# A change to a kernel

A Trainium2 kernel in raw Bass. Each change is traced through the code before it is run; then its result is given, and at the end why.

## The inputs

From the reference program:

~~~python
kernel_name = 'mk_hybrid_d1_jaxref_r4_aa5c6a'
~~~

The reference program's inputs, by name, type and shape:

~~~text
L0_attn_a_x: float32 [4, 1024, 256]
L0_attn_a_M_init: float32 [256, 256]
L0_attn_a_eta_w: float32 [256]
L0_attn_a_eta_b: float32 [1]
L0_attn_a_alpha_w: float32 [256]
L0_attn_a_alpha_b: float32 [1]
L0_attn_a_gate_w: float32 [256]
L0_attn_a_gate_b: float32 [1]
L0_attn_a_vg_w1: float32 [256, 256]
L0_attn_a_vg_w2: float32 [256, 256]
L0_attn_b_Wqkv: float32 [768, 256]
L0_attn_b_bqkv: float32 [768]
L0_attn_b_Wo: float32 [256, 256]
L0_attn_b_bo: float32 [256]
L0_ffn_gate_w: float32 [8, 256]
L0_ffn_w_gate: float32 [8, 256, 352]
L0_ffn_w_up: float32 [8, 256, 352]
L0_ffn_w_down: float32 [8, 352, 256]
L0_ffn_sw_gate: float32 [256, 352]
L0_ffn_sw_up: float32 [256, 352]
L0_ffn_sw_down: float32 [352, 256]
L0_ffn_shared_gate_w: float32 [1, 256]
~~~

## The kernel

This version passes the check below. Parts that the changes do not touch are left out, as marked.

~~~python
import concourse.bass as bass
from concourse import mybir
from contextlib import ExitStack
F32 = mybir.dt.float32
I32 = mybir.dt.int32
U32 = mybir.dt.uint32
BF16 = mybir.dt.bfloat16
ALU = mybir.AluOpType
ACT = mybir.ActivationFunctionType
AX = mybir.AxisListType
P = 128
B, S, D = 4, 1024, 256
TOKENS = B * S
NT = TOKENS // P
KD = D // P
E, TOPK, I = 8, 2, 352
SHARED = E
IP = -(-I // P) * P
KI = IP // P
NBT = (TOKENS * TOPK) // P + E
NB = NBT - 1
XW = D + 16
SRC = 6
AHEAD = 4
LOOK = 8
BESIDE = (TOKENS // P - LOOK) // LOOK
NA = LOOK + 16
PIECE = 8
GU = 2 * I
NS = NT + NB
EPS = 1e-5
def new_semaphore(nc, sems, name):
    sems.append(nc.alloc_semaphore(name))
    return sems[-1]
# ... lines 35 to 41 stand in the diff
    with ctx:
        sb = lambda n, s, d=F32: ctx.enter_context(nc.sbuf_tensor(f"{tag}_{n}", s, d))
# ... lines 44 to 53 stand in the diff
        yb = [row() for u in range(2)]
        mv = sb("mv", [P, NT, 2])
        rstd = sb("rstd", [P, NT])
        eps = sb("eps", [P, 1])
        lg = sb("lg", [P, NT, E + 1])
        EX = NT - LOOK
        extra_T = [row().rearrange("p (k t) -> p k t", k=KD) for u in range(2)]
# ... lines 61 to 63 left out
        iotab = sb("iotab", [1, NBT])
        one256 = sb("one256", [P, NT * E])
        choices = lambda: row().rearrange("p (t e) -> p t e", e=E)
        eq = choices()
        pk = [choices() for k in range(TOPK)]
        mx = [sb(f"mx{k}", [P, NT]) for k in range(TOPK)]
# ... lines 70 to 72 left out
        cw = sb("cw", [P, NT, XW - D])
        pick = sb("pick", [P, NBT, TOPK]); y_weight = sb("y_weight", [P, NBT])
        sg = sb("sg", [P, NT])
# ... lines 76 to 84 left out
        base = sb("base", [P, E])
        CH = TOPK * NT
        pos = sb("pos", [P, CH], I32); part_i = sb("part_i", [P, CH], I32)
        pos_p = sb("pos_p", [P, CH], BF16); pos_j = sb("pos_j", [P, CH], BF16)
        posf = sb("posf", [P, CH])
# ... lines 90 to 100 stand in the diff
        bexi = sb("bexi", [1, NBT], I32)
        ps = [ctx.enter_context(nc.psum_tensor(f"{tag}_ps{i}", [P, 512], F32)) for i in range(8)]
        psT, psH, psG, psU, psD = ps[0], ps[1], ps[2:4], ps[4:6], ps[6]
        psL = ps[7]
        psR = (ps[7][:, 0:NT * E], ps[7][:, NT * E:2 * NT * E])
        psI = ps[7][:, 0:2 * NBT]
# ... lines 107 to 110 left out
        bex_done = sem("bex_done"); slots_ready = sem("slots_ready"); inv_ready = sem("inv_ready"); inv_done = sem("inv_done")
        xn_stored = [sem(f"xn_stored{u}") for u in range(SRC)]
        due = sem("due")
        src_ready = sem("src_ready")
        src_loaded = [sem(f"src_loaded{u}") for u in range(SRC)]
        T_done = sem("T_done"); srcT_ready = sem("srcT_ready")
        g_done = sem("g_done"); u_done = sem("u_done"); silu_done = sem("silu_done")
        hid_ready = sem("hid_ready"); hT_done = sem("hT_done"); hidT_ready = sem("hidT_ready")
# ... lines 119 to 129 stand in the diff
        runs = []
        n = 0
        while n < NS:
            k, width = kind(n), UNROLL[kind(n)]
            like = n
            while NA <= n < LAST and like + 2 < NS and kind(n - 3) == kind(like + 2) == k:
                like += 1
            times = (like - n) // width
# ... lines 138 to 177 stand in the diff
                           allow_small_or_imprecise_dtypes=True)
            nc.gpsimd.iota(iotab[:, :], [[1, NBT]], base=0, channel_multiplier=0,
                           allow_small_or_imprecise_dtypes=True)
            nc.gpsimd.memset(one256[:, :], 1.0)
            nc.gpsimd.memset(upper[:, :], 1.0).then_inc(ones_set, 1)
            pool.wait_ge(ones_set, 1)
            nc.gpsimd.affine_select(out=upper[:, :], in_=upper[:, :], compare_op=ALU.is_gt, fill=0.0,
                                    base=0, pattern=[[1, P]], channel_multiplier=-1).then_inc(consts_done, 1)
            nc.gpsimd.iota(iota_p[:, :], [[1, P]], base=0, channel_multiplier=0, allow_small_or_imprecise_dtypes=True)
# ... lines 187 to 193 stand in the diff
                if j >= SRC:
                    pool.wait_ge(y_sent[u], j // SRC * 16)
                    pool.sem_inc(due, 1)
                nc.gpsimd.indirect_dma_start(
                    out=src[u][:, :], out_offset=None, in_=xn_d,
                    in_offset=bass.IndirectOffsetOnAxis(ap=slots_i[:, j, 0:1].bitcast(U32), axis=0)
# ... lines 200 to 213 stand in the diff
            pool.wait_ge(cw_stored, 16)
            for j in range(AHEAD):
                if j < 2:
                    pool.wait_ge(T_done, NA - 1 + j)
                fetch(j)
            for j in range(NB):
# ... lines 220 to 230 stand in the diff
            act.wait_ge(var_done, 1)
            nc.scalar.activation(rstd[:, :], mv[:, :, 1], ACT.Sqrt, bias=eps[:, :]).then_inc(std_done, 1)
            nc.scalar.preload_act_table(ACT.Silu)
# ... lines 234 to 239 left out
            def gates_out():
                act.wait_ge(lg_ready, 1)
                nc.scalar.activation(half_gate[:, LOOK:], lg[:, LOOK:, E], ACT.Tanh, scale=0.5).then_inc(sg_all, 1)
            def source_out(n, u):
                act.wait_ge(T_done, n + 1)
                nc.scalar.copy(srcT[u][:, :, :].rearrange("p k t -> p (k t)"), psT[:, 0:D]).then_inc(srcT_ready, 1)
# ... lines 246 to 254 left out
            def y_out(n, s, sent=None):
                act.wait_ge(d_done, n + 1)
                if sent is not None:
                    act.wait_ge(y_sent[(s - 2) % SRC], sent)
                nc.scalar.activation(yb[s % 2][:, :], psD[:, 0:D], ACT.Copy, scale=y_weight[:, bass.ds(n - NA, 1)]).then_inc(y_ready, 1)
# ... lines 260 to 262 left out
            def step(n, n0, u, k, i=0):
                here = n0 + u
                look = k == "shared" and n < LOOK
# ... lines 266 to 269 left out
                if 0 <= here - LOOK - 6 < CH // PIECE:
                    lanes(here - LOOK - 6)
                silu_step(n, (n0 + u) % 2)
# ... lines 273 to 275 left out
                if n0 + u + 1 < NS:
                    source_out(n + 1, (n0 + u + 1) % 2)
                if look:
                    extra_out(n * BESIDE + 2)
                if here == LOOK + 1:
# ... lines 281 to 297 left out
        def _(dve):
# ... lines 299 to 311 left out
            def extra(x):
# ... lines 313 to 315 left out
                normalise(2 + x % 4, LOOK + x).then_inc(x_src, 1)
# ... lines 317 to 331 left out
            def choice_weights():
# ... lines 333 to 335 left out
                last.then_inc(cw_ready, 1)
            def choose(k):
                over_e = lambda v: v[:, :, None].to_broadcast([P, NT, E])
                index = iota8[:, None, :].to_broadcast([P, NT, E])
                at = lg[:, :, 0:E] if k == 0 else lg2[:, :, :]
# ... lines 341 to 359 left out
            def counts():
                dve.wait_ge(rank_done, 1)
                flat = lambda v: v[:, :, :].rearrange("p e t -> p (e t)")
# ... lines 363 to 376 left out
                nc.vector.tensor_tensor_scan(bend[:, :], one256[:, 0:E], nblk[:, :], 0.0, ALU.mult, ALU.add)
                dve.drain()
                nc.vector.tensor_tensor(base[:, :], bend[:, :], nblk[:, :], ALU.subtract)
                dve.drain()
                nc.vector.scalar_tensor_tensor(base[:, :], base[:, :], float(P), exc[:, :, 0], ALU.mult, ALU.subtract)
                dve.drain()
            def positions():
                nc.vector.tensor_tensor(slot[:, :, :], exc[:, :, :],
                                        base[:, :, None].to_broadcast([P, E, NT]), ALU.add)
                dve.drain()
                nc.vector.tensor_tensor(slot[:, :, :], slot[:, :, :], by_e(psR[0]), ALU.add)
                dve.drain()
                for k in range(TOPK):
                    nc.vector.tensor_tensor(eq[:, :, :], pk[k][:, :, :], slot[:, :, :].rearrange("p e t -> p t e"), ALU.mult)
                    dve.drain()
                    nc.vector.tensor_reduce(posf[:, k * NT:(k + 1) * NT], eq[:, :, :], AX.X, ALU.add)
# ... lines 393 to 401 left out
            def one_hots(i):
# ... lines 403 to 408 left out
                nc.vector.tensor_tensor(hot_j[:, :, :], iota_j[:, None, :].to_broadcast([P, PIECE, NBT]),
                                        over(pos_j, NBT), ALU.is_equal).then_inc(hot_ready, 1)
# ... lines 411 to 413 left out
                nc.vector.tensor_tensor(hot_id[i % 2][:, :, 0, :], hot_j[:, :, :], over(tile1, NBT), ALU.mult)
                dve.drain().then_inc(inv_ready, 1)
            def slots():
                dve.wait_ge(inv_done, CH // PIECE)
                of_tile, of_lane = psI[:, 0:NBT], psI[:, NBT:2 * NBT]
                nc.vector.tensor_scalar(empty[:, :], of_tile, 0.0, None, ALU.is_equal)
                nc.vector.tensor_scalar(pick[:, :, 1], of_tile, float(NT), None, ALU.is_gt)
                nc.vector.tensor_scalar(place[:, :], of_tile, -1.0, None, ALU.add)
                dve.drain()
                nc.vector.scalar_tensor_tensor(place[:, :], of_lane, float(NT), place[:, :], ALU.mult, ALU.add)
                nc.vector.tensor_scalar(pick[:, :, 0], pick[:, :, 1], -1.0, 1.0, ALU.mult, ALU.add)
# ... lines 425 to 432 stand in the diff
                dve.drain()
                nc.vector.tensor_reduce(bex[:, :], ble[:, :, :], AX.X, ALU.add)
                dve.drain()
                nc.vector.tensor_scalar(bexi[:, :], bex[:, :], float(E - 1), None, ALU.min).then_inc(bex_done, 1)
            def weight_of(n, u):
                mine = pick[:, bass.ds(n - NA, 1), :].rearrange("p a k -> p (a k)")
                nc.vector.scalar_tensor_tensor(mine, src[u][:, D:D + TOPK], 1.0, mine, ALU.mult, ALU.mult,
                                               accum_out=y_weight[:, bass.ds(n - NA, 1)])
            def hidden(n, u, routed=None):
                dve.wait_ge(u_done, n + 1)
                if routed is not None:
                    weight_of(n, routed)
                dve.wait_ge(silu_done, n + 1)
                nc.vector.tensor_tensor(hid[u][:, 0:I], silu[u][:, :], psU[u][:, 0:I], ALU.mult).then_inc(hid_ready, 1)
            def add_shared(n, u, t):
# ... lines 448 to 456 stand in the diff
                dve.wait_ge(T_done, n - 1)
                if isinstance(n, int) and 2 <= n < LOOK + 2:
                    dve.wait_ge(xn_stored[u], n // 2 * 16)
                normalise(u, t).then_inc(src_ready, 1)
            def step(n, n0, u, k, between=None):
                ahead, here = n0 + u + 2, n0 + u
                if kind(ahead) == "shared":
                    source(n + 2, here % 2, n + 2)
                if k == "shared" and n < LOOK:
                    gate_of(n)
                if k == "shared" and n < LOOK:
                    for x in range(n * BESIDE + 4, min(n * BESIDE + 4 + BESIDE, EX)):
                        extra(x)
                if here + 1 < NS:
                    hidden(n + 1, (here + 1) % 2, buffer(here + 1, 0, "routed") if kind(here + 1) == "routed" else None)
                if between is not None:
                    between()
                if k == "shared":
# ... lines 475 to 481 left out
            finding = {LOOK: choose_first, LOOK + 1: lambda: choose(1), LOOK + 2: counts, LOOK + 3: positions,
                       FOUND - 1: block_experts, FOUND: slots}
            for n in range(NA):
                i = n - LOOK - 4
                if i == 0:
                    choice_weights()
                step(n, n, 0, "shared", finding.get(n, (lambda: one_hots(i)) if 0 <= i < CH // PIECE else None))
            for n0, times, k in runs:
                if k == "routed":
                    if times:
                        with dve.Fori(0, times) as i:
                            for u in range(UNROLL[k]):
# ... lines 494 to 520 stand in the diff
                for k in range(KD):
                    last = nc.tensor.transpose(bank[:, k * P:(k + 1) * P], src[u][:, k * P:(k + 1) * P], ident[:, :])
                return last
            def extra_in(x):
# ... lines 525 to 531 left out
            def extra_logits(x):
                pe.wait_ge(x_srcT, x + 1)
                for k in range(KD):
                    last = nc.tensor.matmul(psL[:, x * (E + 1):(x + 1) * (E + 1)], extra_T[x % 2][:, k, :],
                                            W["gate_up"][:, k, (E + 1) * GU:], start=(k == 0), stop=(k == KD - 1))
                if x == EX - 1:
                    last.then_inc(l_lg, 1)
            def ranks():
                pe.wait_ge(chosen, 2)
                flat = both[:, :, :].rearrange("p t e -> p (t e)")
                nc.tensor.matmul(psR[0], upper[:, :], flat, start=True, stop=True)
                nc.tensor.matmul(psR[1], ones[:, :], flat, start=True, stop=True).then_inc(rank_done, 1)
# ... lines 544 to 547 left out
                    last = nc.tensor.matmul(psI, hot_p[i % 2][:, c, :], hot_id[i % 2][:, c, :, :].rearrange("p a j -> p (a j)"),
                                            start=(i == 0 and c == 0), stop=(i == CH // PIECE - 1 and c == PIECE - 1))
                last.then_inc(inv_done, 1)
            def rows_in(n, b, k, loaded):
                if k == "routed":
                    pe.wait_ge(src_loaded[b], loaded)
                elif k == "late":
                    pe.wait_ge(late_loaded[b], 16 * ((n - LAST) // SRC + 1))
                else:
                    pe.wait_ge(src_ready, n + 1)
                if not (isinstance(n, int) and n == 0):
                    pe.wait_ge(srcT_ready, n)
                if isinstance(n, int) and 0 < n <= LOOK:
                    pe.wait_ge(x_srcT, (n - 1) * BESIDE + 2)
                transpose_rows(psT, b).then_inc(T_done, 1)
            def gate_up(n, u, e):
                pe.wait_ge(srcT_ready, n + 1)
                if not (isinstance(n, int) and n < 2):
                    pe.wait_ge(hid_ready, n - 1)
                if isinstance(n, int) and 2 <= n < LOOK + 2:
                    pe.wait_ge(sg_done, n - 1)
                shared = isinstance(e, int) and e == SHARED
                look = isinstance(n, int) and n < LOOK
                for half, (bank, done) in enumerate(((psG, g_done), (psU, u_done))):
                    first = I * (1 - half) if shared else I * half
                    width = I + E + 1 if look and half == 0 else I
                    for k in range(KD):
                        last = nc.tensor.matmul(bank[u][:, 0:width], srcT[u][:, k, :],
                                                W["gate_up"][:, k, bass.ds(e * GU + first, width)],
# ... lines 577 to 582 left out
            def hidden_T(n, u):
                pe.wait_ge(hid_ready, n + 1)
                if not (isinstance(n, int) and n == 0):
                    pe.wait_ge(hidT_ready, n)
                for k in range(KI):
                    last = nc.tensor.transpose(psH[:, k * P:(k + 1) * P], hid[u][:, k * P:(k + 1) * P], ident[:, :])
                last.then_inc(hT_done, 1)
            def down(n, u, e, before):
                pe.wait_ge(hidT_ready, n + 1)
                if before == "shared":
                    pe.wait_ge(d_used, n)
                elif before == "routed":
                    pe.wait_ge(y_ready, n - NA)
                elif before == "late":
                    pe.wait_ge(d_used, n - NB)
                for k in range(KI):
                    last = nc.tensor.matmul(psD[:, 0:D], hidT[u][:, k, :], W["down"][:, k, e, :],
                                            start=(k == 0), stop=(k == KI - 1))
                last.then_inc(d_done, 1)
            def expert(n, k):
                if k != "routed":
                    return SHARED
                return pe.value_load(bexi[0:1, bass.ds(n - NA, 1)], min_val=0, max_val=E - 1)
            def step(n, n0, u, k, i=0, known=None, more=False):
                here = n0 + u
                here_e, before_e = known if known is not None else (expert(n, k), None)
# ... lines 609 to 635 left out
            pe.wait_ge(weights_loaded[0], weights_loaded[1])
# ... lines 637 to 658 left out
def memory_phase(nc, tag, X, x_loaded, stats, ident, ones, work, m0T, w1T, w2T, weights_loaded, rates_w, rates_b, gate_w, gate_b, later_loads):
# ... lines 660 to 662 left out
    with ctx:
        sb = lambda n, s, d=F32: ctx.enter_context(nc.sbuf_tensor(f"{tag}_{n}", s, d))
        sem = lambda n: new_semaphore(nc, sems, f"{tag}_{n}")
        xT = sb("xT", [P, KD, NC, B, XC])
        km = sb("km", [P, KD, ROWS + 2])
        flat = work[:, :, :].rearrange("p t d -> p (t d)")
# ... lines 669 to 700 left out
        ps = [ctx.enter_context(nc.psum_tensor(f"{tag}_ps{i}", [P, 512], F32)) for i in range(8)]
# ... lines 702 to 722 left out
        def _(pool):
# ... lines 724 to 733 left out
            nc.gpsimd.affine_select(out=esel[:, 0, :], in_=esel[:, 0, :], compare_op=ALU.is_equal, fill=0.0,
                                    base=0, pattern=[[0, P]], channel_multiplier=1)
            nc.gpsimd.affine_select(out=esel[:, 1, :], in_=esel[:, 1, :], compare_op=ALU.is_equal, fill=0.0,
                                    base=-1, pattern=[[0, P]], channel_multiplier=1).then_inc(consts, 1)
# ... lines 738 to 806 left out
        def _(dve):
# ... lines 808 to 857 left out
            dve.wait_ge(*weights_loaded)
# ... lines 859 to 882 left out
            nc.vector.tensor_tensor(kks[:, :], kk2[:, 0, :], kk2[:, 1, :], ALU.add).then_inc(kk_ready, 1)
            with dve.Fori(0, NC // 2) as tt:
                for u in range(2):
# ... lines 886 to 889 left out
                    nc.vector.tensor_reduce(ea[:, t, :], sig[u][:, :, 0:CHUNK], AX.X, ALU.add).then_inc(ea_ready, 1)
# ... lines 891 to 912 left out
            def step(tq, v, no_result, first=False):
# ... lines 914 to 929 left out
                for j in range(KD):
                    dve.wait_ge(h_ready, t * KD + (j + 1))
                    nc.vector.tensor_reduce(hs[:, j, :], h[q][:, j, :, c, :], AX.X, ALU.add).then_inc(hs_ready, 1)
# ... lines 933 to 943 left out
                nc.vector.tensor_tensor(prods[:, :, :], prod[:, 0, :, :], prod[:, 1, :, :], ALU.add).then_inc(prods_ready, 1)
# ... lines 945 to 977 left out
            def result(tq, v, i):
                t = pair_tile(tq, v, i)
                dve.wait_ge(f_done, tq * 8 + (v - 2) * 2 + (i + 1))
                nc.vector.tensor_tensor(X[:, t, :], X[:, t, :], psF[:, 0:D], ALU.add).then_inc(f_used, 1)
# ... lines 982 to 991 left out
        def _(pe):
# ... lines 993 to 1016 left out
            nc.tensor.matmul(psK[:, 2 * ROWS:2 * ROWS + 1], ones[:, :], m0n[:, :], start=True, stop=True).then_inc(sc_done, 1)
# ... lines 1018 to 1114 left out
HEADS, HD = 16, 16
GROUP = 4
# ... lines 1117 to 1123 left out
PART_RUNS = [(0, PARTS, 0, 0), (3, 2, 0, 1), (5, 1, 0, 2)]
# ... lines 1125 to 1128 left out
UNITS = QT * GROUP
SLOTS = 2 * QT
SHARE = UNITS // SLOTS
LEAD = 4
# ... lines 1133 to 1160 left out
def load_one(sp, a, b, g, n, qk_d, v_d):
# ... lines 1162 to 1165 left out
    row, count, q_part, k_part = PART_RUNS[i]
# ... lines 1167 to 1175 left out
        last = nc.tensor.matmul(out[j:j + 32, :], stationary[:, j:j + 32], moving, start=True, stop=True,
                                tile_position=(0, j), skip_group_check=True)
# ... lines 1178 to 1202 left out
        last = nc.tensor.matmul(bank[0:GROUP * 3, q * P:(q + 1) * P],
                                a.mx3[:, v * (QT // 2) + q, :, :].rearrange("p r c -> p (r c)"),
                                identb[:, :], start=True, stop=True)
# ... lines 1206 to 1218 left out
        sb = lambda n, s, d=F32: ctx.enter_context(nc.sbuf_tensor(f"{tag}_{n}", s, d))
        sem = lambda n: new_semaphore(nc, sems, f"{tag}_{n}")
# ... lines 1221 to 1223 left out
def qkv_phase(nc, tag, X, stats, ident, identb, wqk, wv, bqk, bv, weights_loaded, a, qk_d, v_d):
# ... lines 1225 to 1227 left out
    with ctx:
        sb = lambda n, s, d=F32: ctx.enter_context(nc.sbuf_tensor(f"{tag}_{n}", s, d))
        sem = lambda n: new_semaphore(nc, sems, f"{tag}_{n}")
# ... lines 1231 to 1237 left out
        ps = [ctx.enter_context(nc.psum_tensor(f"{tag}_ps{i}", [P, 512], F32)) for i in range(6)]
# ... lines 1239 to 1249 left out
        early = [(0, v) for v in range(UNITS)] + [(1, v) for v in range(LEAD * SHARE)]
# ... lines 1251 to 1256 left out
        def _(sp):
            for c in range(NCH):
                u = c % 2
                b, half = divmod(c, NCH // B)
                for m in range(NM):
                    sp.wait_ge(lo_ready, c * NM + m + 1)
                    for i in range(P // (HD * GROUP)):
                        rows = slice(i * HD * GROUP, (i + 1) * HD * GROUP)
                        sp.dma_start(qk_d[m // KD, b, m % KD * (NG // KD) + i, :, :, :, half * CW:(half + 1) * CW]
                                     .rearrange("s d r t -> (d r) s t"), parts[u][m][rows, :, :]).then_inc(parts_stored[u], 16)
# ... lines 1267 to 1298 left out
        def _(act):
# ... lines 1300 to 1315 left out
            act.wait_ge(*weights_loaded)
# ... lines 1317 to 1330 left out
        def _(dve):
# ... lines 1332 to 1341 left out
            def rows(c):
# ... lines 1343 to 1351 left out
            dve.wait_ge(*weights_loaded)
            for c in range(NCH):
# ... lines 1354 to 1359 left out
                for m in range(NM):
# ... lines 1361 to 1363 left out
                    nc.vector.scalar_tensor_tensor(rest[m][:, :], psQ[m % 2][:, :], bqk[:, m:m + 1],
                                                   parts[u][m][:, part_at(m, 0), :], ALU.add, ALU.subtract).then_inc(rest_ready, 1)
                    maxima(c, m)
                for j in range(CT):
                    dve.wait_ge(v_done, c * CT + j + 1)
                    nc.vector.tensor_tensor(vt[u][j][:, :, 0:HD],
                                            psV[j % 2][:, 0:D].rearrange("p (h d) -> p h d", d=HD),
                                            bv[:, :].rearrange("p (h d) -> p h d", d=HD), ALU.add).then_inc(v_ready, 1)
                    maxima(c, NM + j)
        @block.tensor
        def _(pe):
# ... lines 1375 to 1390 left out
            pe.wait_ge(*weights_loaded)
# ... lines 1392 to 1436 left out
def scores_phase(nc, tag, X, ident, identb, bo, a, qk_d, v_d, O):
# ... lines 1438 to 1440 left out
    with ctx:
        sb = lambda n, s, d=F32: ctx.enter_context(nc.sbuf_tensor(f"{tag}_{n}", s, d))
        sem = lambda n: new_semaphore(nc, sems, f"{tag}_{n}")
# ... lines 1444 to 1553 left out
        def _(pe):
# ... lines 1555 to 1569 left out
            def sums(b, g, s, part, first=False):
# ... lines 1571 to 1637 left out
def out_projection_phase(nc, tag, X, stats, ident, wo, weights_loaded, O):
# ... lines 1639 to 1641 left out
    with ctx:
        sb = lambda n, s, d=F32: ctx.enter_context(nc.sbuf_tensor(f"{tag}_{n}", s, d))
        sem = lambda n: new_semaphore(nc, sems, f"{tag}_{n}")
        o = [sb(f"o{u}", [P, D]) for u in range(4)]
        oT = [sb(f"oT{u}", [P, KD, P]) for u in range(2)]
        psT = [ctx.enter_context(nc.psum_tensor(f"{tag}_psT{u}", [P, 512], F32)) for u in range(2)]
# ... lines 1648 to 1664 left out
        def _(dve):
            with dve.Fori(0, NT // 4) as tt:
                for u in range(4):
                    t = tt * 4 + u
                    dve.wait_ge(y_done, t + 1)
                    nc.vector.tensor_tensor(X[:, t, :], X[:, t, :], psY[u % 2][:, 0:D], ALU.add).then_inc(y_used, 1)
                    dve.wait_ge(y_used, t + 1)
                    nc.vector.bn_stats(stats[:, t, :], X[:, t, :])
        @block.tensor
        def _(pe):
            def transposes(t, u, first=False):
# ... lines 1676 to 1678 left out
                for k in range(KD):
                    last = nc.tensor.transpose(psT[u % 2][:, k * P:(k + 1) * P], o[u][:, k * P:(k + 1) * P], ident[:, :])
# ... lines 1681 to 1690 left out
            pe.wait_ge(*weights_loaded)
# ... lines 1692 to 1700 left out
def memory_moe_attention_moe_kernel(nc, x, m0T, w1T, w2T, rates_w, rates_b, gate_w, gate_b,
                                    gate_up, down_a, down_b, wqk, wv, wo, bqk, bv, bo, out):
    ctx = ExitStack()
    with ctx:
        def alloc(where, name, shape, dtype=F32):
            return where.enter_context(nc.sbuf_tensor(name, shape, dtype))
        X = alloc(ctx, "X", [P, NT, D])
        stats = alloc(ctx, "stats", [P, NT, 6])
        ident = alloc(ctx, "ident", [P, P]); identb = alloc(ctx, "identb", [P, P], BF16)
        ones = alloc(ctx, "ones", [P, P])
        work = alloc(ctx, "work", [P, NT, D])
        W = {}
# ... lines 1713 to 1719 stand in the diff
        x_loaded = [sem(f"x_loaded{q}") for q in range(B)]; memory_loaded = sem("memory_loaded"); moe_loaded = sem("moe_loaded"); experts_loaded = sem("experts_loaded")
        attention_loaded = sem("attention_loaded"); zero_ready = sem("zero_ready")
        ident_ready = sem("ident_ready"); wo_loaded = sem("wo_loaded")
        def load_down(sp, down, loaded):
# ... lines 1724 to 1726 left out
        with first_half:
# ... lines 1728 to 1731 left out
            W["down"] = alloc(first_half, "W_down1", [P, KI, E + 1, D])
            W["gate_up"] = alloc(first_half, "W_gate_up1", [P, KD, (E + 1) * GU + E + 1])
            def later_loads(sp):
                sp.dma_start(W["gate_up"][:, :, :], gate_up).then_inc(moe_loaded, 16)
                sp.wait_ge(zero_ready, 1)
                load_down(sp, W["down"], moe_loaded)
                for dst, src in ((Wqk, wqk), (Wv, wv)):
                    sp.dma_start(dst[:, :, :], src).then_inc(attention_loaded, 16)
# ... lines 1740 to 1742 left out
            with nc.Block() as block:
                @block.sync
                def _(sp):
                    for q, loaded in enumerate(x_loaded):
                        tiles = slice(q * NT // len(x_loaded), (q + 1) * NT // len(x_loaded))
                        sp.dma_start(X[:, tiles, :], x[:, tiles, :]).then_inc(loaded, 16)
                    for dst, src in ((M0, m0T), (W1, w1T), (W2, w2T), (Rw, rates_w)):
                        sp.dma_start(dst[:, :, :], src).then_inc(memory_loaded, 16)
# ... lines 1751 to 1754 left out
                def _(dve):
                    nc.vector.memset(W["down"][I % P:P, I // P, :, :], 0.0)
                    nc.vector.memset(ones[:, :], 1.0)
                    dve.drain().then_inc(zero_ready, 1)
                @block.gpsimd
                def _(pool):
                    nc.gpsimd.memset(ident[:, :], 0.0).then_inc(ident_ready, 1)
                    pool.wait_ge(ident_ready, 1)
                    nc.gpsimd.affine_select(out=ident[:, :], in_=ident[:, :], compare_op=ALU.not_equal, fill=1.0,
                                            base=0, pattern=[[-1, P]], channel_multiplier=1).then_inc(ident_ready, 1)
# ... lines 1765 to 1771 stand in the diff
        with second_half:
            W["down"] = alloc(second_half, "W_down2", [P, KI, E + 1, D])
            W["gate_up"] = alloc(second_half, "W_gate_up2", [P, KD, (E + 1) * GU + E + 1]); Wo = alloc(second_half, "Wo", [P, KD, D])
            with nc.Block() as block:
                @block.vector
                def _(dve):
                    nc.vector.memset(W["down"][I % P:P, I // P, :, :], 0.0)
                    dve.drain().then_inc(zero_ready, 1)
                @block.sync
                def _(sp):
                    sp.dma_start(Wo[:, :, :], wo).then_inc(wo_loaded, 16)
                    sp.dma_start(W["gate_up"][:, :, :], gate_up).then_inc(experts_loaded, 16)
# ... lines 1784 to 1790 stand in the diff
    from concourse.bass_utils import run_bass_kernel_spmd
    a = {name: np.asarray(v) for name, v in inputs.items()}
    mem = lambda n: a["L0_attn_a_" + n]
    att = lambda n: a["L0_attn_b_" + n]
    moe = lambda n: a["L0_ffn_" + n]
    tiles = lambda w: w.reshape(-1, P, w.shape[-1]).transpose(1, 0, 2)
    wqkv = att("Wqkv").reshape(HEADS, 3, HD, D)
    bqkv = att("bqkv").reshape(HEADS, 3, HD)
    by_group = lambda v: v.reshape(NG, GROUP, *v.shape[1:])
    experts = lambda n: np.concatenate([moe("w_" + n), moe("sw_" + n)[None]])
    routed = np.concatenate([moe("w_gate"), moe("w_up")], axis=2).transpose(1, 0, 2).reshape(D, E * GU)
    router = np.concatenate([moe("gate_w"), moe("shared_gate_w")]).T
    gate_up = np.concatenate([routed, moe("sw_up"), moe("sw_gate"), router], axis=1)
    down = experts("down")
    arrays = {
        "x": mem("x").reshape(NT, P, D).transpose(1, 0, 2),
        "m0T": tiles(mem("M_init").T), "w1T": tiles(mem("vg_w1").T), "w2T": tiles(mem("vg_w2").T),
        "rates_w": tiles(np.stack([mem("eta_w"), mem("alpha_w")], 1)),
        "rates_b": np.concatenate([mem("eta_b"), mem("alpha_b")]).reshape(2, 1),
        "gate_w": mem("gate_w").reshape(KD, P).T, "gate_b": mem("gate_b").reshape(1, 1),
        "gate_up": tiles(gate_up),
        "down_a": down[:, :I // P * P].reshape(E + 1, I // P, P, D).transpose(2, 1, 0, 3),
        "down_b": down[:, I // P * P:].transpose(1, 0, 2),
        "wqk": tiles(by_group(wqkv[:, 0:2]).transpose(4, 2, 0, 3, 1).reshape(D, 2 * D)),
        "wv": tiles(wqkv[:, 2].transpose(2, 0, 1).reshape(D, D)), "wo": tiles(att("Wo").T),
        "bqk": by_group(bqkv[:, 0:2]).transpose(2, 0, 3, 1).reshape(2 * KD, P).T,
        "bv": bqkv[:, 2].reshape(1, D), "bo": att("bo").reshape(1, D),
    }
    nc = bacc.Bacc("TRN2", target_bir_lowering=False, num_devices=1)
    feeds, args = {}, []
    for name, v in arrays.items():
# ... lines 1822 to 1828 stand in the diff
~~~

## The check

Each version is built for the chip and then run in the instruction-level simulator with its race detector on. The run must end, and the outputs must be finite and agree with the reference within bounds. A version can fail by a data race, a semaphore race, a deadlock, NaN or inf, wrong values, a read of memory that it has not written, or a refusal by the build. The simulator fills memory that was never written with NaN and refuses most reads of bytes that still belong to an earlier tile. The race detector takes semaphore waits and drains, with what follows from them, as order. Queue order serves between TensorE's matmuls and transposes, except in the row-tile case below; on another engine it does not order a compute instruction's write after an earlier compute instruction's read, whatever the distance. It also counts as data races, when nothing orders them, two engines on one PSUM bank and 32-partition quadrant, reads included; two matmuls from different row tiles of one tiling mode into one bank and quadrant; and two Pool instructions in which different Q7 cores both read or both write the same 16 partitions, the cores being counted from each operand's start partition. A wait on an engine's compute instruction covers its earlier compute instructions. Most reads of SBUF or PSUM bytes last written under another tensor's name are refused, padding included.

## Change 1, to the kernel above

~~~diff
--- before.py
+++ after.py
@@ -35,7 +35,7 @@
 def release(nc, sems):
     nc.clear_and_free_semaphores(sems)
     nc.all_engine_barrier()
-def ffn_phase(nc, tag, X, stats, ident, ones, work, W, weights_loaded, xn_d, acc, last=False):
+def ffn_phase(nc, tag, X, stats, ident, ones, work, W, weights_loaded, xn_d, ys, out=None):
     ctx = ExitStack()
     sems = []
     ctx.callback(release, nc, sems)
@@ -44,10 +44,14 @@
         sem = lambda n: new_semaphore(nc, sems, f"{tag}_{n}")
         GS = 4
         flat = work[:, :, :].rearrange("p t d -> p (t d)")
-        rows = iter(range(-(-SRC * XW // D), NT))
+        GOT = 3
+        SRCL = 4
+        srcT = [flat[:, u * D:(u + 1) * D].rearrange("p (k t) -> p k t", k=KD) for u in range(2)]
+        src = [flat[:, 2 * D + u * XW:2 * D + (u + 1) * XW] for u in range(SRC)]
+        assert 2 * D + SRCL * XW <= (NT - GOT * GS * TOPK) * D
+        got = [work[:, NT - (g + 1) * GS * TOPK:NT - g * GS * TOPK, :].rearrange("p (t k) d -> p t k d", k=TOPK) for g in range(GOT)]
+        rows = iter(range(-(-(2 * D + SRC * XW) // D), NT))
         row = lambda: work[:, next(rows), :]
-        src = [flat[:, u * XW:(u + 1) * XW] for u in range(SRC)]
-        srcT = [row().rearrange("p (k t) -> p k t", k=KD) for u in range(2)]
         silu = [sb(f"silu{u}", [P, I]) for u in range(2)]
         hid = [sb(f"hid{u}", [P, IP]) for u in range(2)]
         hidT = [sb(f"hidT{u}", [P, KI, P]) for u in range(2)]
@@ -90,11 +94,11 @@
         iota_p = sb("iota_p", [P, P], BF16); iota_j = sb("iota_j", [P, NBT], BF16)
         tile1 = sb("tile1", [P, CH], BF16)
         lane = sb("lane", [P, 1])
-        dump = sb("dump", [P, 1])
+        dump = sb("dump", [P, NBT])
         hot_p = [sb(f"hot_p{u}", [P, PIECE, P], BF16) for u in range(2)]
         hot_j = sb("hot_j", [P, PIECE, NBT], BF16)
         hot_id = [sb(f"hot_id{u}", [P, PIECE, 2, NBT], BF16) for u in range(2)]
-        place = sb("place", [P, NBT]); empty = sb("empty", [P, NBT])
+        place = sb("place", [P, NBT]); empty = sb("empty", [P, NBT]); row_of = sb("row_of", [P, NBT])
         slots_i = sb("slots_i", [P, NBT, 2], I32)
         ble = sb("ble", [1, NBT, E])
         bex = sb("bex", [1, NBT])
@@ -119,11 +123,12 @@
         d_done = sem("d_done"); d_used = sem("d_used")
         y_ready = sem("y_ready")
         y_sent = [sem(f"y_sent{u}") for u in range(SRC)]
-        acc_set = sem("acc_set"); cw_ready = sem("cw_ready"); cw_stored = sem("cw_stored")
+        cw_ready = sem("cw_ready"); cw_stored = sem("cw_stored")
         hot_ready = sem("hot_ready"); lane_done = sem("lane_done")
-        late_loaded = [sem(f"late_loaded{u}") for u in range(SRC)]
-        x_back = [sem(f"x_back{g}") for g in range(NT // GS)]
-        late_sent = sem("late_sent")
+        late_loaded = [sem(f"late_loaded{u}") for u in range(SRCL)]
+        got_loaded = [sem(f"got_loaded{g}") for g in range(GOT)]
+        got_used = [sem(f"got_used{g}") for g in range(GOT)]
+        by_pool = sem("by_pool"); pool_half = sem("pool_half"); by_dve = sem("by_dve"); out_stored = sem("out_stored")
         LAST = NA + NB
         kind = lambda n: "shared" if n < NA else "routed" if n < LAST else "late"
         UNROLL = {"shared": 2, "routed": SRC, "late": 2}
@@ -138,40 +143,46 @@
             runs.append((n, times, k))
             n += max(times * width, 1)
         tile = lambda n, k: n if k == "shared" else n - NB
-        buffer = lambda n0, u, k: (n0 + u) % 2 if k == "shared" else (n0 - NA + u) % SRC if k == "routed" else (n0 - LAST + u) % SRC
+        buffer = lambda n0, u, k: (n0 + u) % 2 if k == "shared" else (n0 - NA + u) % SRC if k == "routed" else (n0 - LAST + u) % SRCL
         sent_by = lambda u: 16 * len(range(u, NB, SRC))
         FOUND = LOOK + 4 + CH // PIECE + 1
-        summed = acc[0:TOKENS, :].rearrange("(p t) d -> p t d", t=NT)
+        results = ys[0:TOPK * TOKENS, :].rearrange("(p t k) d -> p t k d", t=NT, k=TOPK)
+        NG4 = NT // GS
+        POOLS = (2, 4, 6)
         kept = xn_d.rearrange("(p t) d -> p t d", t=NT)
         block = ctx.enter_context(nc.Block())
         @block.sync
         def _(sp):
-            def sum_from(t):
-                sp.dma_start(summed[:, t:t + GS, :], X[:, t:t + GS, :]).then_inc(acc_set, 16)
-            for t in range(NA, NT, GS):
-                sum_from(t)
             for n in range(LOOK):
                 sp.wait_ge(src_ready, n + 1)
                 sp.dma_start(kept[:, n, 0:D], src[n % 2][:, 0:D]).then_inc(xn_stored[n % 2], 16)
                 for x in range(n * BESIDE, (n + 1) * BESIDE):
                     sp.wait_ge(x_src, x + 1)
                     sp.dma_start(kept[:, LOOK + x, 0:D], src[2 + x % 4][:, 0:D]).then_inc(xn_stored[2 + x % 4], 16)
-            for t in range(0, NA, GS):
-                if t == LOOK:
-                    sp.wait_ge(cw_ready, 1)
-                    sp.dma_start(kept[:, :, D:XW], cw[:, :, :]).then_inc(cw_stored, 16)
-                sp.wait_ge(d_used, t + GS)
-                sum_from(t)
-            for l in range(NT - NA):
-                sp.wait_ge(hid_ready, NB + NA + l - SRC + 1 if l >= SRC else NA + (NB - 1 - l) // SRC * SRC + l + 1)
-                sp.dma_start(src[l % SRC][:, 0:D], kept[:, NA + l, 0:D]).then_inc(late_loaded[l % SRC], 16)
+            sp.wait_ge(cw_ready, 1)
+            sp.dma_start(kept[:, :, D:XW], cw[:, :, :]).then_inc(cw_stored, 16)
+            for l in range(SRCL):
+                sp.wait_ge(hid_ready, NA + (NB - 1 - l) // SRC * SRC + l + 1)
+                sp.dma_start(src[l][:, 0:D], kept[:, NA + l, 0:D]).then_inc(late_loaded[l], 16)
             for u in range(SRC):
                 sp.wait_ge(y_sent[u], sent_by(u))
-            if last:
-                sp.wait_ge(late_sent, 16 * (NT - NA))
-            else:
-                for t in [*range(NA, NT, GS), *range(0, NA, GS)]:
-                    sp.dma_start(X[:, t:t + GS, :], summed[:, t:t + GS, :]).then_inc(x_back[t // GS], 16)
+            for g in range(GOT):
+                sp.dma_start(got[g][:, :, :, :], results[:, g * GS:(g + 1) * GS, :, :]).then_inc(got_loaded[g], 16)
+            for l in range(SRCL, NT - NA):
+                sp.wait_ge(hid_ready, LAST + l - SRCL + 1)
+                sp.dma_start(src[l % SRCL][:, 0:D], kept[:, NA + l, 0:D]).then_inc(late_loaded[l % SRCL], 16)
+            for g in range(GOT, NG4):
+                sp.wait_ge(got_used[g % GOT], g // GOT)
+                sp.dma_start(got[g % GOT][:, :, :, :], results[:, g * GS:(g + 1) * GS, :, :]).then_inc(got_loaded[g % GOT], 16)
+            if out is not None:
+                for g in range(NG4):
+                    if g in POOLS:
+                        sp.wait_ge(by_pool, POOLS.index(g) + 1)
+                    else:
+                        sp.wait_ge(by_dve, len([f for f in range(g + 1) if f not in POOLS]))
+                    sp.wait_ge(d_used, min((g + 1) * GS, NT))
+                    sp.dma_start(out[:, g * GS:(g + 1) * GS, :], X[:, g * GS:(g + 1) * GS, :]).then_inc(out_stored, 16)
+                sp.wait_ge(out_stored, 16 * NG4)
         @block.gpsimd
         def _(pool):
             nc.gpsimd.iota(iota8[:, :], [[1, E]], base=-E, channel_multiplier=0,
@@ -187,7 +198,7 @@
             nc.gpsimd.iota(iota_j[:, :], [[1, NBT]], base=0, channel_multiplier=0, allow_small_or_imprecise_dtypes=True)
             nc.gpsimd.iota(tile1[:, :], [[1, CH]], base=1, channel_multiplier=0, allow_small_or_imprecise_dtypes=True)
             nc.gpsimd.iota(lane[:, :], [[1, 1]], base=0, channel_multiplier=1, allow_small_or_imprecise_dtypes=True)
-            nc.gpsimd.iota(dump[:, :], [[1, 1]], base=TOKENS + 1, channel_multiplier=1,
+            nc.gpsimd.iota(dump[:, :], [[P, NBT]], base=TOPK * (TOKENS + 1), channel_multiplier=1,
                            allow_small_or_imprecise_dtypes=True).then_inc(consts_done, 1)
             def fetch(j):
                 u = j % SRC
@@ -200,14 +211,10 @@
                 ).then_inc(src_loaded[u], 16)
             def send(j):
                 pool.wait_ge(y_ready, j + 1)
-                if j == 0:
-                    pool.wait_ge(acc_set, 16 * (NT // GS))
-                else:
-                    pool.wait_ge(y_sent[(j - 1) % SRC], ((j - 1) // SRC + 1) * 16)
                 pool.sem_inc(due, 1)
                 nc.gpsimd.indirect_dma_start(
-                    out=acc, out_offset=bass.IndirectOffsetOnAxis(ap=slots_i[:, j, 1:2].bitcast(U32), axis=0),
-                    in_=yb[j % 2][:, :], in_offset=None, compute_op=ALU.add).then_inc(y_sent[j % SRC], 16)
+                    out=ys, out_offset=bass.IndirectOffsetOnAxis(ap=slots_i[:, j, 1:2].bitcast(U32), axis=0),
+                    in_=yb[j % 2][:, :], in_offset=None).then_inc(y_sent[j % SRC], 16)
             pool.wait_ge(slots_ready, 1)
             for u in range(SRC):
                 pool.wait_ge(xn_stored[u], 16 * (LOOK // 2 if u < 2 else EX // 4))
@@ -220,11 +227,17 @@
                 if j + AHEAD < NB:
                     fetch(j + AHEAD)
                 send(j)
-            if last:
-                pool.wait_ge(y_sent[(NB - 1) % SRC], sent_by((NB - 1) % SRC))
-                for t in range(NA, NT):
-                    pool.wait_ge(d_used, t + 1)
-                    pool.dma_start(summed[:, t, :], X[:, t, :], accum_op=ALU.add).then_inc(late_sent, 16)
+            for g in POOLS:
+                at, t = got[g % GOT], g * GS
+                pool.wait_ge(got_loaded[g % GOT], 16 * (g // GOT + 1))
+                pool.wait_ge(d_used, min(t + GS, NA))
+                nc.gpsimd.tensor_tensor(at[:, :, 0, :], at[:, :, 0, :], at[:, :, 1, :], ALU.add).then_inc(pool_half, 1)
+                pool.wait_ge(pool_half, POOLS.index(g) + 1)
+                if t >= NA:
+                    pool.wait_ge(d_used, t + GS)
+                nc.gpsimd.tensor_tensor(X[:, t:t + GS, :], X[:, t:t + GS, :], at[:, :, 0, :], ALU.add).then_inc(by_pool, 1)
+                pool.wait_ge(by_pool, POOLS.index(g) + 1)
+                pool.sem_inc(got_used[g % GOT], 1)
         @block.scalar
         def _(act):
             nc.scalar.preload_act_table(ACT.Sqrt)
@@ -425,8 +438,11 @@
                 dve.drain()
                 nc.vector.scalar_tensor_tensor(place[:, :], pick[:, :, 1], -float(NT), place[:, :], ALU.mult, ALU.add)
                 dve.drain()
-                nc.vector.scalar_tensor_tensor(slots_i[:, :, 1], empty[:, :], dump[:, :], place[:, :], ALU.mult, ALU.add)
-                nc.vector.tensor_scalar(slots_i[:, :, 0], place[:, :], 0.0, None, ALU.max).then_inc(slots_ready, 1)
+                nc.vector.tensor_scalar(slots_i[:, :, 0], place[:, :], 0.0, None, ALU.max)
+                nc.vector.scalar_tensor_tensor(row_of[:, :], place[:, :], float(TOPK), pick[:, :, 1], ALU.mult, ALU.add)
+                nc.vector.tensor_tensor(empty[:, :], empty[:, :], dump[:, :], ALU.mult)
+                dve.drain()
+                nc.vector.tensor_tensor(slots_i[:, :, 1], empty[:, :], row_of[:, :], ALU.add).then_inc(slots_ready, 1)
             def block_experts():
                 nc.vector.tensor_tensor(ble[:, :, :], bend[0:1, None, :].to_broadcast([1, NBT, E]),
                                         iotab[:, :, None].to_broadcast([1, NBT, E]), ALU.is_le)
@@ -448,9 +464,14 @@
                 dve.wait_ge(d_done, n + 1)
                 nc.vector.scalar_tensor_tensor(X[:, t, :], psD[:, 0:D], sg[:, bass.ds(t, 1)], X[:, t, :],
                                                ALU.mult, ALU.add).then_inc(d_used, 1)
-            def shared_alone(n, t):
-                dve.wait_ge(d_done, n + 1)
-                nc.vector.tensor_scalar(X[:, t, :], psD[:, 0:D], sg[:, t:t + 1], None, ALU.mult).then_inc(d_used, 1)
+            def combine(g):
+                at, t = got[g % GOT], g * GS
+                dve.wait_ge(got_loaded[g % GOT], 16 * (g // GOT + 1))
+                nc.vector.tensor_tensor(at[:, :, 0, :], at[:, :, 0, :], at[:, :, 1, :], ALU.add)
+                dve.drain()
+                nc.vector.tensor_tensor(X[:, t:t + GS, :], X[:, t:t + GS, :], at[:, :, 0, :], ALU.add).then_inc(by_dve, 1)
+                dve.wait_ge(by_dve, len([f for f in range(g + 1) if f not in POOLS]))
+                dve.sem_inc(got_used[g % GOT], 1)
             def row_stats(t):
                 nc.vector.bn_stats(stats[:, t, :], X[:, t, :])
             def source(n, u, t):
@@ -494,27 +515,24 @@
                                 step(i * UNROLL[k] + (n0 + u), n0, u, k)
                     else:
                         step(n0, n0, 0, k)
+            def finish(g):
+                if g in POOLS:
+                    dve.wait_ge(by_pool, POOLS.index(g) + 1)
+                else:
+                    combine(g)
+                if out is None:
+                    for t in range(g * GS, (g + 1) * GS):
+                        row_stats(t)
+            turn = {2: (0,), 3: (1,), 4: (2,), 5: (3,), 6: (4,), 7: (5,)}
             for n in range(LAST, NS):
                 t = n - NB
                 step(n, n, 0, "late")
-                if last:
-                    dve.wait_ge(acc_set, 16 * (NT // GS))
-                    shared_alone(n, t)
-                    continue
-                if t >= NA + 2:
-                    dve.wait_ge(d_used, t)
-                    row_stats(t - 1)
-                early = (t - NA - 2) * GS
-                if 0 <= early < NA:
-                    dve.wait_ge(x_back[early // GS], 16)
-                    for e in range(early, early + GS):
-                        row_stats(e)
-                dve.wait_ge(x_back[t // GS], 16)
                 add_shared(n, n % 2, t)
-            if not last:
-                dve.wait_ge(d_used, NT)
-                for t in [NA, NT - 1]:
-                    row_stats(t)
+                for g in turn.get(t - NA, ()):
+                    finish(g)
+            dve.wait_ge(d_used, NT)
+            for g in (7, 6):
+                finish(g)
         @block.tensor
         def _(pe):
             def transpose_rows(bank, u):
@@ -1713,7 +1731,7 @@
         Wqk = alloc(ctx, "Wqk", [P, KD, 2 * D]); Wv = alloc(ctx, "Wv", [P, KD, D])
         Bqk = alloc(ctx, "Bqk", [P, 2 * KD]); Bv = alloc(ctx, "Bv", [P, D]); Bo = alloc(ctx, "Bo", [P, D])
         xn_d = nc.dram_tensor("normalised_rows", [TOKENS, XW], F32).ap()
-        sums = nc.dram_tensor("sums", [TOKENS + P, D], F32).ap()
+        ys = nc.dram_tensor("expert_rows", [TOPK * TOKENS + NBT * P, D], F32).ap()
         qk_d = nc.dram_tensor("query_key_parts", [2, B, NG, PARTS, HD, GROUP, S], BF16).ap()
         v_d = nc.dram_tensor("values", [B, P, QT, HEADS * VC], F32).ap()
         sem = lambda n: ctx.enter_context(nc.semaphore(n))
@@ -1765,7 +1783,7 @@
                     pool.wait_ge(ident_ready, 2)
                     nc.gpsimd.tensor_copy(identb[:, :], ident[:, :])
             memory_phase(nc, "mem", X, x_loaded, stats, ident, ones, work, M0, W1, W2, (memory_loaded, 16 * 7), Rw, Rb, Gw, Gb, later_loads)
-            ffn_phase(nc, "moe1", X, stats, ident, ones, work, W, (moe_loaded, 16 * 3), xn_d, sums)
+            ffn_phase(nc, "moe1", X, stats, ident, ones, work, W, (moe_loaded, 16 * 3), xn_d, ys)
         attention_phase(nc, "att", X, stats, ident, identb, Wqk, Wv, Bqk, Bv, Bo, (attention_loaded, 16 * 5),
                         qk_d, v_d, work)
         second_half = ExitStack()
@@ -1784,7 +1802,7 @@
                     sp.wait_ge(zero_ready, 2)
                     load_down(sp, W["down"], experts_loaded)
             out_projection_phase(nc, "out", X, stats, ident, Wo, (wo_loaded, 16), work)
-            ffn_phase(nc, "moe2", X, stats, ident, ones, work, W, (experts_loaded, 16 * 3), xn_d, out, True)
+            ffn_phase(nc, "moe2", X, stats, ident, ones, work, W, (experts_loaded, 16 * 3), xn_d, ys, out)
 def kernel(**inputs):
     import numpy as np
     import concourse.bacc as bacc
@@ -1822,7 +1840,7 @@
         v = np.ascontiguousarray(v)
         feeds[f"in_{name}_dram"] = v
         args.append(nc.dram_tensor(f"in_{name}_dram", v.shape, mybir.dt.from_np(v.dtype), kind="ExternalInput").ap())
-    args.append(nc.dram_tensor("out_0_dram", (TOKENS + P, D), F32, kind="ExternalOutput").ap())
+    args.append(nc.dram_tensor("out_0_dram", (P, NT, D), F32, kind="ExternalOutput").ap())
     memory_moe_attention_moe_kernel(nc, *args)
     r = run_bass_kernel_spmd(nc, [feeds], core_ids=[0])
-    return r.results[0]["out_0_dram"][:TOKENS].reshape(P, NT, D).transpose(1, 0, 2).reshape(B, S, D)
+    return r.results[0]["out_0_dram"].transpose(1, 0, 2).reshape(B, S, D)
~~~

### Trace

1. Hunks in order.
- Signature: `acc, last` become `ys, out`.
- Layout of `work`: `srcT` moves to floats 0..511 and `src[u]` to 512+272u. New `got` has 3 groups of 8 rows, counted down from row 32. `rows` restarts.
- `dump` becomes [P, 72]; `row_of` is new.
- Semaphores: `late_loaded` shrinks to SRCL=4. `got_loaded`, `got_used`, `by_pool`, `pool_half`, `by_dve`, `out_stored` are new. `acc_set`, `x_back`, `late_sent` go.
- `buffer` for late tiles becomes modulo SRCL. `results`, `POOLS` are new.
- sync: sums to DRAM go; late loads are split in two loops around the `got` loads; the output store is new.
- gpsimd: `send` scatters without adding; groups 2, 4, 6 are combined here.
- vector: `slots` index arithmetic, `combine`, `finish`, new late loop.
- Host: `ys` DRAM tensor, output shape.

2. Constants: NT=32, NA=24, NBT=72, NB=71, LAST=95, NS=103, CH=64, so there are 8 late tiles, l=0..7 (n=95..102).

3. Layout. `src` spans 512..2143, and `rows` starts at ceil(2144/256)=9. The old code started at 7 and gave rows 7 and 8 to `srcT`, so later buffers still begin at row 9. `got[0]` is rows 24..31, `got[1]` 16..23, `got[2]` 8..15 (floats 2048..4095). The assert has 512+4·272=1600 <= 2048, so src[0..3] are clear of `got`. src[5] (1872..2143) and `yb` (rows 9 and 10) overlap `got[2]`. Can a `got` load hit them while live? The loads follow `sp.wait_ge(y_sent[u], sent_by(u))` for every u, which follows the last y_ready, hence d_done, hence every routed hidden and transpose. That wait closes it for those buffers. The printed `extra_T` and selection buffers (`eq`, `pk`) serve before `slots`; other row users stand in left-out lines.

4. Scatter indices. An empty slot has of_tile=0, of_lane=0, so place=-1 and row_of=-2. `dump` gives 8194+128j+p, and the sum is 8192+128j+p, at most 8192+9215, inside 8192+72·128 rows. A filled slot gives 2·place+k, in 0..8191. All rows are distinct, so removing the waits between sends in `send` leaves no two scatters on one row. `empty` is written in place after its own reader chain and drained before the final add. The values are well below 2^24.

5. `yb` reuse: `y_out` with `sent` waits for y_sent of block s-2, and the scatter only needs its own row. The `acc_set` wait had protected a seed of `acc` that no longer exists. Nothing is left exposed there.

6. `got` handshakes, with possible deadlock. sync loads g=0,1,2 first, then l=4..7 (hid_ready 96..99), then g=3..7. hidden(98) is issued in DVE's step(97), before `finish(0)` at t-NA=2 (n=97), so hid_ready 99 arrives. g=3 needs got_used[0]>=1 from combine(0); g=4 needs combine(1) at n=98; g=5 needs Pool's g=2, which waits d_used 12. g=6 needs combine(3), at n=100. g=7 needs Pool's g=4, d_used 20. `finish(5)` at n=102 needs load g=5, already possible. At the end 7 then 6: Pool's g=6 needs d_used 28. No cycle.

7. Pool operands: `got` and X are SBUF, same start partition, fp32. The in-place half-sum is followed by `pool.wait_ge(pool_half, ...)` before its result is read, which is the wait that the Trainium skill asks for between dependent Pool instructions. X groups of Pool (8..11, 16..19, 24..27) are guarded by d_used; DVE's statistics wait for `by_pool`.

8. Output stores: g waits `by_pool` or `by_dve` with counts 1..5 for groups 0,1,3,5,7, matching DVE's order of combining. The d_used wait covers the shared part.

9. Late source tiles. The writer on sync: l=0..3 go to src[0..3], each after the last routed user (l=0: hid_ready 91, block 66; l=3: 94, block 69). Then l=4 goes to src[0] after hid_ready 96, incrementing late_loaded[0] from 16 to 32; l=5 to src[1]; l=6 to src[2]; l=7 to src[3]. The write side does wait for the previous reader.

10. The reader on TensorE. `buffer` gives b=(n-LAST)%4. `rows_in` stands in the printed kernel and no hunk reaches it: `pe.wait_ge(late_loaded[b], 16 * ((n - LAST) // SRC + 1))`, still with SRC=6. By hand:
- l=0..3: b=0..3, waits 16, right.
- l=4: b=0, 16·(4//6+1)=16, but its own load brings 32.
- l=5: b=1, waits 16, needs 32.
- l=6: b=2, 16·(6//6+1)=32, right.
- l=7: b=3, 32, right.
So the divisor matches the old six-slot ring and not the new four-slot one.

11. Does another wait order l=4's load before its transposes? The rest of `rows_in` is `pe.wait_ge(srcT_ready, n)`; the x_srcT wait is only for n<=8. srcT_ready comes from ScalarE after earlier transposes, with no link to sync's l=4 DMA. gate_up and hidden come after the transposes. `got_loaded` reaches DVE only, and g=0..2 are queued before the l=4 load; a combine of these therefore says nothing of it. g=3's load is issued later on the same queue, and `combine(3)`, which waits for it, comes only at n=100, after the transposes of n=99. Lines 609 to 635, the caller, are left out and no printed line there adds such a wait.

12. Consequence: the DMA writing src[0] (issued once hid_ready reaches 96) and the TensorE read of src[0] for n=99 are unordered, and likewise src[1] for n=100. Sync also first waits for all sends and issues three 1 MiB loads before l=4, so the read may well see tile 24's rows in place of tile 28's. The same unordered pair would then give wrong values too, but the access pair itself is reported first. The semaphore is already at 16 from l=0, so the wait is not one that two increments compete to meet.

13. Weighing: layout, indices, handshakes and Pool operands hold. The under-counted late_loaded wait is unordered on every schedule, in both ffn phases, moe1 first. The forecast is a data race on src[0] between the late load and the transposes of n=99, with stale rows as the secondary symptom.

Verdict before the run: it fails with a data race (chance of passing: 4 in 100).

### Result

The version failed with a data race.

~~~text
RaceCondition: Single-core race (core 0)
READ(work) without proper synchronization with prior op WRITE(work) that updates moe1_late_loaded0 to 32, but this READ only waited on moe1_late_loaded0 >= 16. The prior op is SDMA packets on HWDGE queue of SP (qSPDynamicHW) engines 0,1,2,3,4,5,6,7,8,9,10,11,12,13,14,15 (#59 on engine 0).
Prior Instruction I-2752 :  SP DMACopy wait:S[moe1_hid_ready]>=96 out=[dt.float32@work_set+512:[[8192, 128], [1, 256]]] in=[dt.float32@normalised_rows_set+7616:[[8704, 128], [1, 256]]] queue=qSPDynamicHW mode=Copy oob_is_err=True cce_op=AluOpType.bypass single_packet=False ant_dge_precooked=True  update:S[moe1_late_loaded0]+=16
Current Instruction I-6345 :  PE Matmult wait:S[moe1_srcT_ready]>=99 out=[dt.float32@moe1_ps0_set:[[512, 128], [1, 128]]] in=[dt.float32@ident_set:[[128, 128], [1, 128]], dt.float32@work_set+512:[[8192, 128], [1, 128]]] start_tensor_calc=True stop_tensor_calc=True is_transpose=True tile_size=(128, 128) tile_position=(0, 0) 
~~~

## Trying a fix

Step 10 found this fault: I-2752 is the l=4 load of src[0] (work+512, issued at hid_ready 96), which brings moe1_late_loaded0 to 32; transpose I-6345 (srcT_ready 99) had waited for 16 only. `rows_in` must divide by SRCL, the divisor `buffer` uses.

~~~diff
--- before.py
+++ after.py
@@ -571,5 +571,5 @@
                     pe.wait_ge(src_loaded[b], loaded)
                 elif k == "late":
-                    pe.wait_ge(late_loaded[b], 16 * ((n - LAST) // SRC + 1))
+                    pe.wait_ge(late_loaded[b], 16 * ((n - LAST) // SRCL + 1))
                 else:
                     pe.wait_ge(src_ready, n + 1)
~~~

The waits become 16 for l=0 to 3 and 32 for l=4 to 7, matching each slot's own loads. The l=4 load needs hid_ready 96, the sends and three `got` loads, none of which depends on tile 99, so the stricter wait adds no cycle. Each second load follows the first reader's wait. A fault hidden behind the first race, in the group handshakes or in left-out users of `work`, remains possible but appears less likely than a pass. Chance of passing: 88 in 100.

The patched version passed the check.

The run confirms that the one-line divisor removes the reported race and hides no second one; the patched version was not run on a chip. The patch cures the fault: transposes for l=4 and l=5 now wait for their own rows, while l=0 to 3, 6 and 7 keep their old counts. It adds no order beyond that, and gives up no part of the change. The printed lines show no other place with this slip.

## Why change 1 failed

The deciding rule is from the Trainium skill's DMA page: data has landed only once that DMA's full increment arrives, and a reader must wait for it. In the kernel before the change, divisor, buffers and semaphores all had period SRC, so l=4 and l=5 were first uses of their slots and 16 was right. A chip could transpose old rows or part-landed ones, so it would be harmed as well.

The trace in hindsight. Step 10 decided it, and the run of the patched version bears it out.

Step 11 is false in "`got_loaded` reaches DVE only": Pool also runs `pool.wait_ge(got_loaded[g % GOT], 16 * (g // GOT + 1))`. The conclusion survives, since neither wait orders the transpose of n=99 after l=4's load.

Step 7 overstates the Trainium skill. Its GPSIMD page asks for the wait where a different Q7 core wrote the partitions; here all operands start at partition 0, so each core reads what it wrote itself. The wait is still an order that the race detector takes.

Step 11 left the caller in the omitted lines open; the reported race shows that nothing there orders the pair. The patched version's pass supports steps 3 to 9 in the simulator only. The stale rows of step 12 would come from the same wait, and the patch removes them.

To carry over. When a buffer ring changes length, check every buffer index, semaphore list and wait count that divides or takes a remainder by the old length, including those in functions the diff leaves alone, and run the first reuse of a slot by hand.
